# A change to a kernel

A Trainium2 kernel in raw Bass for eight cores. Each change is traced through the code before it is run; then its result is given, and at the end why.

## The inputs

From the reference program:

~~~python
kernel_name = 'mk_early_fusion_d2_tok_img768_r4_0912c6'
~~~

The reference program's inputs, by name, type and shape, before any split over the cores:

~~~text
x: float32 [32, 3, 64, 64]
txt: float32 [32, 77, 192]
L0_tok_W: float32 [192, 768]
L0_tok_b: float32 [192]
L0_attn_qkv_weight: float32 [576, 192]
L0_attn_qkv_bias: float32 [576]
L0_attn_proj_weight: float32 [192, 192]
L0_attn_proj_bias: float32 [192]
L0_ffn_gate_w: float32 [8, 192]
L0_ffn_shared_gate: float32 [2, 768, 192]
L0_ffn_shared_up: float32 [2, 768, 192]
L0_ffn_shared_down: float32 [2, 192, 768]
L0_ffn_routed_gate: float32 [8, 768, 192]
L0_ffn_routed_up: float32 [8, 768, 192]
L0_ffn_routed_down: float32 [8, 192, 768]
L1_attn_W_in: float32 [192, 1548]
L1_attn_conv_w: float32 [4, 1548]
L1_attn_theta_raw: float32 [1, 1, 12, 64, 1]
L1_attn_w_int_raw: float32 [1, 1, 6, 2, 64, 1]
L1_attn_decay_slopes: float32 [12]
L1_attn_score_scale: float32 [12]
L1_attn_score_bias: float32 [12]
L1_attn_phase_scale: float32 [12]
L1_attn_gated_norm_weight: float32 [1536]
L1_attn_W_readout: float32 [12, 128, 384]
L1_attn_W_gate: float32 [192, 1536]
L1_attn_W_out: float32 [2304, 192]
L1_ffn_ln1_g: float32 [192]
L1_ffn_ln1_b: float32 [192]
L1_ffn_qkv_w: float32 [576, 192]
L1_ffn_proj_w: float32 [192, 192]
L1_ffn_proj_b: float32 [192]
L1_ffn_ln2_g: float32 [192]
L1_ffn_ln2_b: float32 [192]
L1_ffn_gate_w: float32 [8, 192]
L1_ffn_gate_b: float32 [8]
L1_ffn_w1: float32 [8, 768, 192]
L1_ffn_b1: float32 [8, 768]
L1_ffn_w2: float32 [8, 192, 768]
L1_ffn_b2: float32 [8, 192]
~~~

## The kernel

This version passes the check below. Parts that the changes do not touch are left out, as marked.

~~~python
from contextlib import ExitStack, contextmanager
import numpy as np
import concourse.bass as bass
from concourse import mybir
F32 = mybir.dt.float32
BF16 = mybir.dt.bfloat16
I32 = mybir.dt.int32
ALU = mybir.AluOpType
ACT = mybir.ActivationFunctionType
X = mybir.AxisListType.X
NCORES = 8
BALL, NP_, NTXT, D = 32, 16, 77, 192
B = BALL // NCORES
L = NP_ + NTXT
T = B * L
TP = 124
TPG = 3
SPG = 4
GT = TP * TPG
G = T // GT
NTILE = T // TP
D1 = D - 128
KP = 768
HEADS, HD = 12, 16
HID, NE = 768, 8
IC = HID // 128
assert GT == SPG * L and G * GT == T and G == 1
class Core:
    def __init__(self, nc, ctx):
        self.nc = nc
        self.cleared = []
        self.stored = nc.alloc_semaphore("stored")
        self.H = self.sb(ctx, "H", [TP, NTILE * D])
        self.x0 = self.sb(ctx, "x0", [128, T])
        self.x1 = self.sb(ctx, "x1", [128, T])
        self.gmax = self.sb(ctx, "gmax", [128, 2])
        self.wmax = self.sb(ctx, "wmax", [128, 2])
        self.ident = self.sb(ctx, "ident", [128, 128])
        self.ones_row = self.sb(ctx, "ones_row", [1, 128])
        self.eps5 = self.sb(ctx, "eps5", [128, 1])
        self.eps6 = self.sb(ctx, "eps6", [128, 1])
        self.eps10 = self.sb(ctx, "eps10", [128, 1])
        self.kbd = self.sb(ctx, "kbd", [128, HEADS // 4, SPG, 4, L])
        self.vo = self.sb(ctx, "vo", [L, SPG, HEADS, HD + 1])
        self.PS = ctx.enter_context(nc.psum_tensor("PS", [128, 8, 512], F32))
    def sb(self, ctx, name, shape, dt=F32):
        return ctx.enter_context(self.nc.sbuf_tensor(name, shape, dt))
    def keep_busy(self, pe, count, bank=7):
        unit = self.ident[:, :].bitcast(BF16)
        for _ in range(count):
            pe.matmul(self.PS[:, bank, 0:256], unit[:, 0:128], unit[:, :], start=True, stop=True)
    def sem(self, ctx, name):
        self.sems.append(self.nc.alloc_semaphore(name))
        return self.sems[-1]
    @contextmanager
    def phase(self, last=False):
        self.sems = []
        with ExitStack() as ctx:
            yield ctx
        if last:
            return
        for sem in self.sems:
            self.nc.gpsimd.sem_clear(sem)
        self.nc.extend_free_semaphores([sem.num for sem in self.cleared])
        self.cleared = self.sems
NTT = 22
TTP = BALL * NTXT // NTT
NPT = BALL * NP_ // 128
NST = NTT + NPT
def rows_of(first, count):
    at = first
    while at < first + count:
        n = min(first + count, (at // TP + 1) * TP) - at
        yield at - first, at % TP, at // TP, n
        at += n
def embed(k, a, loads, mw, aw):
    nc = k.nc
    KC = KP // 128
    with k.phase() as ctx:
        NE_ = BALL * NP_ + D
# ... lines 81 to 87 stand in the diff
        sd, rs, nb = (k.sb(ctx, "em_" + n, [128, NST + NTILE]) for n in ("sd", "rs", "nb"))
        xt = k.sb(ctx, "em_xt", [TP, NTILE, D])
        chunk_in = [k.sem(ctx, f"em_chunk_in{c}") for c in range(KC)]
        text_in = [k.sem(ctx, f"em_text_in{g}") for g in range(4)]
        weight_in = [k.sem(ctx, f"em_weight_in{c}") for c in range(2)]
        fixed_in = k.sem(ctx, "em_fixed_in")
        unit_in = k.sem(ctx, "em_unit_in")
        consts = k.sem(ctx, "em_consts")
        mm = k.sem(ctx, "em_mm")
        ev = k.sem(ctx, "em_ev")
        joined = k.sem(ctx, "em_joined")
        stats = k.sem(ctx, "em_stats")
        aggr = [k.sem(ctx, f"em_aggr{g}") for g in range(6)]
        sd_ready = [k.sem(ctx, f"em_sd_ready{g}") for g in range(6)]
        rs_set = [k.sem(ctx, f"em_rs_set{g}") for g in range(6)]
# ... lines 103 to 109 stand in the diff
        TEXT = (0, 1, 2, 3)
        IMAGE, OWN = 4, 5
# ... lines 112 to 130 stand in the diff
                    text(g)
                    pixels(2 * g)
                    pixels(2 * g + 1)
                sp.dma_start(bp[:, :], a["tok_b"]).then_inc(fixed_in, 16)
                text(TEXT[-1])
                sp.dma_start(k.ident[:, :], a["c_ident"]).then_inc(unit_in, 16)
                for q in range(B):
                    for row, p, t, n in rows_of(q * L + NP_, NTXT):
                        sp.dma_start(k.H[p:p + n, t * D:(t + 1) * D], a["txt"][q, row:row + n, :]).then_inc(joined, 16)
                for c in range(2):
                    sp.dma_start(*aw.loads[c]).then_inc(weight_in[c], 16)
                loads(sp)
# ... lines 143 to 149 stand in the diff
                po.memset(k.kbd[:, :, :, :, :], 0.0)
                for u in range(SPG):
                    po.memset(k.vo[:, u, :, HD:HD + 1], 1.0)
            @block.vector
            def _(v):
                v.memset(k.ones_row[:, :], 1.0).then_inc(consts, 1)
                v.memset(k.eps5[:, :], 1e-5).then_inc(consts, 1)
                v.memset(k.eps6[:, :], 1e-6).then_inc(consts, 1)
# ... lines 158 to 164 stand in the diff
                        v.wait_ge(text_in[g], 16)
                    if g == OWN:
# ... lines 167 to 173 stand in the diff
                    for x in range(lo, hi):
                        v.bn_aggr(mv[0:p, x, :], st[0:p, x, :]).then_inc(aggr[g], 1)
                def scale_of(g):
                    lo, hi, p = groups[g]
                    v.wait_ge(sd_ready[g], 1)
# ... lines 179 to 200 stand in the diff
                spread_of(0)
# ... lines 202 to 224 stand in the diff
                v.tensor_reduce(k.gmax[0:D1, 1:2], k.PS[0:D1, 5, 0:TTP + 128], X, ALU.max)
            @block.tensor
            def _(pe):
                pe.wait_ge(consts, 3)
                for c in range(KC):
                    pe.wait_ge(chunk_in[c], 16)
                    for m in range(NPT):
                        pe.matmul(k.PS[:, m, 0:D], xp[:, c, m * 128:(m + 1) * 128], wp[:, c, :], start=(c == 0), stop=False)
                pe.wait_ge(fixed_in, 16)
# ... lines 234 to 251 stand in the diff
                mw.load_small(act)
                def root(g):
                    lo, hi, p = groups[g]
                    act.wait_ge(aggr[g], hi - lo)
                    act.activation(sd[0:p, lo:hi], mv[0:p, lo:hi, 1], ACT.Sqrt, bias=k.eps5[0:p, :]).then_inc(sd_ready[g], 1)
                def sizes(g):
# ... lines 258 to 274 stand in the diff
                act.preload_act_table_set("natural_log_exp_and_others")
                act.wait_ge(x_turned, 1)
                act.activation(k.x0[:, :], k.PS[:, 6, 0:GT], ACT.Copy)
                act.activation(k.x1[0:D1, :], k.PS[0:D1, 7, 0:GT], ACT.Copy)
class Spread:
    def __init__(self, k, ctx, tag):
        self.st = k.sb(ctx, tag + "st", [TP, NTILE * 6])
        self.mv = k.sb(ctx, tag + "mv", [TP, NTILE * 2])
    def sums(self, v, src, t):
        return v.bn_stats(self.st[:, t * 6:(t + 1) * 6], src[:, t * D:(t + 1) * D])
    def aggregate(self, v, t):
        return v.bn_aggr(self.mv[:, t * 2:t * 2 + 2], self.st[:, t * 6:t * 6 + 6])
class Column:
    def __init__(self, k, ctx, tag, gain):
        self.gain = gain
        self.gb = k.sb(ctx, tag + "gb", [128, 4])
        self.gb_in = k.nc.alloc_semaphore(tag + "gb_in")
    def load(self, sp):
        for n, ap in enumerate(self.gain):
            sp.dma_start(self.gb[0:128, n:n + 1], ap[0:128, :]).then_inc(self.gb_in, 16)
            sp.dma_start(self.gb[0:D1, n + 2:n + 3], ap[128:D, :]).then_inc(self.gb_in, 16)
class Norm:
    def __init__(self, k, ctx, tag, src, xt, keep=None, gain=None, spread=None, column=None, again=False):
        self.k, self.src, self.xt, self.keep, self.gain = k, src, xt, keep, gain
        self.known = spread is not None
        self.spread = spread if self.known else Spread(k, ctx, tag)
        self.st, self.mv = self.spread.st, self.spread.mv
        self.sd = k.sb(ctx, tag + "sd", [TP, NTILE])
        self.rs = k.sb(ctx, tag + "rs", [TP, NTILE])
        self.column = column
        self.again = again
        self.gb = column.gb if column else k.sb(ctx, tag + "gb", [128, 4])
        self.stats = k.sem(ctx, tag + "stats")
        self.aggr = k.sem(ctx, tag + "aggr")
        self.sd_ready = k.sem(ctx, tag + "sd_ready")
        self.rs_ready = k.sem(ctx, tag + "rs_ready")
        self.xt_ready = k.sem(ctx, tag + "xt_ready")
        self.turned = k.sem(ctx, tag + "turned")
        self.gb_in = column.gb_in if column else k.sem(ctx, tag + "gb_in")
        self.x0_ready = k.sem(ctx, tag + "x0_ready")
        self.x1_ready = k.sem(ctx, tag + "x1_ready")
    def load(self, sp):
        if self.gain and not self.column:
            for n, ap in enumerate(self.gain):
                sp.dma_start(self.gb[0:128, n:n + 1], ap[0:128, :]).then_inc(self.gb_in, 16)
                sp.dma_start(self.gb[0:D1, n + 2:n + 3], ap[128:D, :]).then_inc(self.gb_in, 16)
    def vector(self, v, wait=None):
        mv, src = self.mv, self.src
        if not self.known:
            for t in range(NTILE):
                if wait is not None:
                    v.wait_ge(wait, t + 1)
                self.spread.sums(v, src, t).then_inc(self.stats, 1)
            for t in range(NTILE):
                v.wait_ge(self.stats, t + 1)
                self.spread.aggregate(v, t).then_inc(self.aggr, 1)
        v.wait_ge(self.sd_ready, 1)
        v.reciprocal(self.rs[:, :], self.sd[:, :]).then_inc(self.rs_ready, 1)
        v.wait_ge(self.rs_ready, 1)
        for t in range(NTILE):
            dst = self.xt[:, t, :] if self.keep is None else self.keep[:, t * D:(t + 1) * D]
            v.tensor_scalar(dst, src[:, t * D:(t + 1) * D], mv[:, t * 2:t * 2 + 1],
                            self.rs[:, t:t + 1], ALU.subtract, ALU.mult).then_inc(self.xt_ready, 1)
    def tensor(self, pe):
        k = self.k
        for j in range(NTILE):
            pe.wait_ge(self.xt_ready, j + 1)
            pe.transpose(k.PS[:, 0, j * TP:(j + 1) * TP], self.xt[:, j, 0:128], k.ident[0:TP, 0:TP])
            ins = pe.transpose(k.PS[0:D1, 1, j * TP:(j + 1) * TP], self.xt[:, j, 128:D], k.ident[0:TP, 0:TP])
        ins.then_inc(self.turned, 1)
        k.keep_busy(pe, 5)
        self.done(pe)
    def root(self, act):
        if not self.known:
            act.wait_ge(self.aggr, NTILE)
        var = self.mv[:, :].rearrange("p (t s) -> p t s", s=2)[:, :, 1]
        if self.again:
            act.activation(self.sd[:, :], var, ACT.Sqrt, scale=1.0 + 1e-5, bias=self.k.eps10[0:TP, :]).then_inc(self.sd_ready, 1)
            return
        act.activation(self.sd[:, :], var, ACT.Sqrt, bias=self.k.eps5[0:TP, :]).then_inc(self.sd_ready, 1)
    def rows_a(self, act):
# ... lines 356 to 358 left out
        act.wait_ge(self.turned, 1)
        if self.gain:
            act.activation(k.x0[:, :], k.PS[:, 0, 0:GT], ACT.Identity, scale=gb[:, 0:1], bias=gb[:, 1:2]).then_inc(self.x0_ready, 1)
        else:
            act.activation(k.x0[:, :], k.PS[:, 0, 0:GT], ACT.Copy).then_inc(self.x0_ready, 1)
    def rows_b(self, v):
# ... lines 365 to 367 left out
        v.wait_ge(self.turned, 1)
# ... lines 369 to 372 left out
    def done(self, e):
# ... lines 374 to 376 left out
    def __init__(self, k, ctx, tag, w, proj, home=None):
# ... lines 378 to 388 left out
def attention(k, tag, resid, aw, spread, smooth=False, sync_work=None, pool_work=None, twice=None, twice_column=None, setup=None):
# ... lines 390 to 394 left out
    EARLY = 2 * 128
    HALF = 64
    ROWS = (slice(0, HALF), slice(HALF, 128), slice(0, HALF))
    VA = HD + 1
    RING = 4
    with k.phase() as ctx:
# ... lines 401 to 414 left out
        if twice:
            rows = qT[0:TP, 0:2, :].rearrange("p a n -> p (a n)")[:, 0:NTILE * D].rearrange("p (t d) -> p t d", d=D)
            outer = Norm(k, ctx, tag + "no_", k.H, None, keep=resid, spread=spread)
            inner = Norm(k, ctx, tag + "ni_", k.H, rows, gain=twice, spread=spread, column=twice_column, again=True)
        names = ("smooth_ln", "smooth_sum", "smooth_exp", "smooth_cs", "smooth_inv", "smoothed", "x_smoothed",
                 "q_mm", "k_mm", "r_mm", "q_ev", "k_ev_a", "k_ev_v", "v_mm", "v_ev", "s_mm", "q_rest", "mx_ready",
                 "s_free", "p_ready", "p_turned", "pt_ready", "o_mm", "rz_ready", "o_ready", "o_turned", "ot_ready",
                 "y_mm", "y_added", "stats", "rows_set", "ones_set")
        s = {n: k.sem(ctx, tag + n) for n in names}
        SB, KB, RB, TB, TO, OB = (0, 1, 2), 3, 5, (4, 5), 3, (6, 7)
        def after(e, sem, count):
            if count > 0:
                e.wait_ge(s[sem], count)
        def ready(e):
            e.wait_ge(aw.w_in, 16 * (2 if smooth else 4))
        def keys_of(c):
            rows, bank = (ROWS[c], KB) if c < 2 else (slice(HALF, 128), RB)
            return k.PS[rows, bank, 0:GT].rearrange("p (s l) -> p s l", s=SPG)
        def share_of(c, j):
            rows = ROWS[c] if c < 2 else slice(HALF, 128)
# ... lines 435 to 441 left out
        with nc.Block() as block:
# ... lines 443 to 460 left out
            def _(v):
                if inner:
# ... lines 463 to 465 left out
                    inner.done(v)
                if smooth:
# ... lines 468 to 485 left out
                    for part in (slice(0, EARLY), slice(EARLY, WC)):
                        for c, (ww, n) in enumerate(((w0, 128), (w1, D1))):
                            v.tensor_scalar(ww[0:n, part], ww[0:n, part], sm[0:n, 12 + c:13 + c], None, ALU.mult).then_inc(s["smoothed"], 1)
                ready(v)
# ... lines 490 to 496 left out
                def shift(n):
                    h = n % RING
                    v.wait_ge(s["s_mm"], n + 1)
                    v.tensor_reduce(mx[:, h, :], scores_of(n), X, ALU.max).then_inc(s["mx_ready"], 1)
# ... lines 501 to 527 left out
                for j in range(TPG):
# ... lines 529 to 532 left out
                    spread.sums(v, resid, j).then_inc(s["stats"], 1)
                    v.wait_ge(s["stats"], j + 1)
                    spread.aggregate(v, j)
            @block.scalar
            def _(act):
                if inner:
                    inner.root(act)
                    outer.root(act)
                    inner.rows_a(act)
                if smooth:
# ... lines 543 to 549 left out
                    for c, (xx, n) in enumerate(((k.x0, 128), (k.x1, D1))):
                        act.activation(xx[0:n, :], xx[0:n, :], ACT.Copy, scale=sm[0:n, 14 + c:15 + c]).then_inc(s["x_smoothed"], 1)
                if setup:
                    setup_first(act)
                ready(act)
                if not smooth:
                    act.preload_act_table(ACT.Exp)
                def keep_q():
                    act.wait_ge(s["q_mm"], 1)
                    act.activation(qT[:, 0, :], k.PS[:, SB[0], 0:GT], ACT.Copy).then_inc(s["q_ev"], 1)
                def keep_last_q():
                    act.wait_ge(s["r_mm"], 1)
                    act.activation(qT[0:HALF, 2, :], k.PS[0:HALF, RB, 0:GT], ACT.Copy).then_inc(s["q_ev"], 1)
                def keep_k():
                    act.wait_ge(s["k_mm"], 1)
                    for j in range(4):
                        ins = act.activation(kbd[ROWS[0], 0, :, j, :], keys_of(0), ACT.Copy, scale=share_of(0, j))
# ... lines 567 to 571 left out
                def turned_p(n):
                    act.wait_ge(s["p_turned"], n + 1)
                    after(act, "o_mm", n - RING + 1)
                    act.activation(PT[:, n % RING, :, :], k.PS[0:L, TB[n % 2], 0:4 * L].rearrange("p (j l) -> p j l", j=4),
                                   ACT.Copy).then_inc(s["pt_ready"], 1)
                def turned_out(u):
                    act.wait_ge(s["o_turned"], u + 1)
                    act.activation(oT0[:, u * L:(u + 1) * L], k.PS[:, TO, 0:L], ACT.Copy)
                    act.activation(oT1[0:D1, u * L:(u + 1) * L], k.PS[0:D1, TO, L:2 * L], ACT.Copy).then_inc(s["ot_ready"], 1)
# ... lines 581 to 596 left out
            def _(pe):
                if inner:
                    k.keep_busy(pe, 10)
                    inner.tensor(pe)
                else:
                    k.keep_busy(pe, 26)
                ready(pe)
# ... lines 604 to 606 left out
                def block_of(b):
                    wc = slice(b * 128, (b + 1) * 128)
# ... lines 609 to 611 left out
                def values(u):
                    t = slice(u * L, (u + 1) * L)
# ... lines 614 to 628 left out
                def turn(n):
                    after(pe, "pt_ready", n - 1)
                    pe.wait_ge(s["p_ready"], n + 1)
                    for j in range(4):
                        ins = pe.transpose(k.PS[0:L, TB[n % 2], j * L:(j + 1) * L], P[:, n % RING, j, :], k.ident[0:L, 0:L])
                    ins.then_inc(s["p_turned"], 1)
# ... lines 635 to 659 left out
                for n in range(NU):
                    if n + 3 < NU:
                        scores(n + 3)
                    turn(n)
# ... lines 664 to 667 left out
                    if n >= NU - 3:
                        k.keep_busy(pe, 3, SB[0])
                def project(j):
                    pe.wait_ge(s["ot_ready"], ((j + 1) * TP - 1) // L + 1)
                    t = slice(j * TP, (j + 1) * TP)
# ... lines 673 to 677 left out
                k.keep_busy(pe, 3, TB[0])
# ... lines 679 to 684 left out
                k.keep_busy(pe, 10, TB[0])
SLOTS = 3
LOW_AHEAD = 1
class ExpertBuffers:
    def __init__(self, k, ctx, tag, up, down, n_up, gate, gate_b=None):
# ... lines 690 to 723 left out
    def low(self, po, e):
        h = e % SLOTS
        every = slice(0, self.n_up)
# ... lines 727 to 729 left out
        po.tensor_tensor(self.dl[:, h, :], self.fd[:, h, :], self.high(self.fd, h, slice(0, IC * D)), ALU.subtract).then_inc(self.down_low, 1)
def nc_sem(k, name):
    return k.nc.alloc_semaphore(name)
class Router:
    def __init__(self, k, ctx, tag, cw, on_softmax, eb, norm, b2=None, n_cols=NE):
# ... lines 735 to 747 left out
        self.done = 0
# ... lines 749 to 763 left out
    def logits(self, pe):
        k, eb = self.k, self.eb
        pe.wait_ge(eb.gate_in, 16 * eb.n_gate)
        for t in range(NTILE):
            y = k.PS[0:TP, self.BANK, t * NE:(t + 1) * NE]
            c = slice(t * TP, (t + 1) * TP)
            pe.matmul(y, k.x0[:, c], eb.g0[:, :], start=True, stop=False)
            ins = pe.matmul(y, k.x1[0:D1, c], eb.g1[:, :], start=False, stop=True)
            if t < NTILE - 1:
                k.keep_busy(pe, 2, 5)
# ... lines 774 to 785 left out
    def scalar(self, act):
        k, eb = self.k, self.eb
        act.activation(eb.xh[:, :], k.x0[:, :], ACT.Copy).then_inc(self.x_high, 1)
        act.wait_ge(self.norm.x1_ready, 1)
        act.activation(eb.xr[0:D1, :], k.x1[0:D1, :], ACT.Copy).then_inc(self.x_high, 1)
        act.wait_ge(self.l_mm, 1)
        act.activation(self.lg[:, :, :], k.PS[0:TP, self.BANK, 0:NTILE * NE].rearrange("p (t e) -> p t e", e=NE),
                       ACT.Copy).then_inc(self.l_ready, 1)
        act.wait_ge(self.shifted, 1)
        act.activation(self.pr[:, :, :], self.pr[:, :, :], ACT.Exp).then_inc(self.exp_ready, 1)
    def turned_weights(self, act):
        act.wait_ge(self.cw_turned, 1)
        act.activation(self.cwT[:, :], self.k.PS[0:NTILE * NE, self.BANK, 0:TP], ACT.Copy).then_inc(self.cwT_ready, 1)
    def after(self, v, ins):
        self.done += 1
        ins.then_inc(self.step, 1)
        v.wait_ge(self.step, self.done)
    def shift(self, v):
# ... lines 804 to 812 left out
        self.norm.done(v)
# ... lines 814 to 819 left out
        self.after(v, v.tensor_reduce(self.r1[:, 0, :], lg[:, :, :], X, ALU.max))
        v.tensor_tensor(self.pr[:, :, :], lg[:, :, :], self.over(0), ALU.subtract).then_inc(self.shifted, 1)
    def normalise(self, v):
        v.wait_ge(self.exp_ready, 1)
        if self.on_softmax:
            self.after(v, v.tensor_reduce(self.r1[:, 1, :], self.pr[:, :, :], X, ALU.add))
            self.after(v, v.reciprocal(self.r1[:, 2, :], self.r1[:, 1, :]))
            self.after(v, v.tensor_tensor(self.pr[:, :, :], self.pr[:, :, :], self.over(2), ALU.mult))
    def best(self, v, n):
# ... lines 829 to 833 left out
        self.after(v, v.tensor_reduce(self.r1[:, 3, :], src[:, :, :], X, ALU.max))
        self.after(v, v.tensor_tensor(cand[:, :, :], src[:, :, :], self.over(3), ALU.is_equal))
        self.after(v, v.tensor_tensor(cand[:, :, :], cand[:, :, :], self.rank[:, :, :], ALU.mult))
        self.after(v, v.tensor_reduce(self.r1[:, 4, :], cand[:, :, :], X, ALU.max))
        self.after(v, v.tensor_tensor(oh[:, :, :], cand[:, :, :], self.over(4), ALU.is_equal))
    def weights(self, v):
# ... lines 840 to 842 left out
        self.after(v, v.tensor_reduce(r1[:, 5, :], pr[:, :, :], X, ALU.add))
# ... lines 844 to 849 left out
    def add_biases(self, v, t):
        v.wait_ge(self.b_mm, t + 1)
        r = self.k.H[:, t * D:(t + 1) * D]
        v.tensor_tensor(r, self.k.PS[0:TP, self.BANK, 0:D], r, ALU.add).then_inc(self.b_added, 1)
def experts(k, tag, cw, n_exp, eb, gated, on_softmax, src, spread, out=None, gain=None, add_in=False, b1=None, b2=None, sync_more=None,
# ... lines 855 to 858 left out
    NB = 3
# ... lines 860 to 868 left out
    with k.phase(last=out is not None) as ctx:
# ... lines 870 to 872 left out
        hi = k.sb(ctx, tag + "hi", [128, NB, GT], BF16)
        lo = k.sb(ctx, tag + "lo", [128, NB, GT], BF16)
# ... lines 875 to 887 left out
        stats = k.sem(ctx, tag + "stats")
        def after(e, sem, count):
            if count > 0:
                e.wait_ge(sem, count)
        with nc.Block() as block:
            @block.sync
            def _(sp):
# ... lines 895 to 903 left out
                if out is not None:
                    for j in (0, 2):
                        sp.wait_ge(y_added, (n_exp - 1) * TPG + j + 1)
                        sp.dma_start(out[:, j, :], k.H[:, j * D:(j + 1) * D]).then_inc(k.stored, 16)
                    sp.wait_ge(k.stored, 16 * TPG)
            @block.gpsimd
            def _(po):
                if add_in:
                    po.tensor_tensor(k.H[:, :], k.H[:, :], src[:, :], ALU.add).then_inc(added, 1)
# ... lines 913 to 917 left out
            def _(pe):
                def first(e, c):
# ... lines 920 to 931 left out
                    for q in range(NQ):
                        w = slice(q * HID + c * 128, q * HID + (c + 1) * 128)
# ... lines 934 to 941 left out
                def second(e, c):
# ... lines 943 to 947 left out
                    w = slice(c * D, (c + 1) * D)
                    dh = eb.high(fd, h, w)
                    for j in range(TPG):
# ... lines 951 to 953 left out
                        t = slice(j * TP, (j + 1) * TP)
                        pe.matmul(y, hi[:, c % NB, t], dh, start=(c == 0 and j != 1), stop=False)
                        pe.matmul(y, hi[:, c % NB, t], dl[:, h, w], start=False, stop=False)
                        ins = pe.matmul(y, lo[:, c % NB, t], dh, start=False, stop=(c == IC - 1 and j != 0))
# ... lines 958 to 962 left out
                k.keep_busy(pe, 8)
# ... lines 964 to 976 left out
                if out is None:
                    k.keep_busy(pe, 18, GATE[1])
            @block.scalar
            def _(act):
                norm.root(act)
# ... lines 982 to 988 left out
                for e in range(n_exp):
                    for c in range(IC):
# ... lines 991 to 1002 left out
                        act.activation(hi[:, c % NB, :], up_bank(n), ACT.Copy).then_inc(hi_ready, 1)
                if out is None:
                    act.preload_act_table(ACT.Sqrt)
                else:
                    act.wait_ge(y_added, (n_exp - 1) * TPG + 2)
                    act.dma_start(out[:, 1, :], k.H[:, D:2 * D]).then_inc(k.stored, 16)
            @block.vector
            def _(v):
                def add(e, j):
# ... lines 1012 to 1019 left out
                    r = k.H[:, j * D:(j + 1) * D]
# ... lines 1021 to 1024 left out
                for e in range(n_exp):
                    for c in range(IC):
# ... lines 1027 to 1042 left out
                        v.tensor_tensor(lo[:, c % NB, :], up_bank(n), hi[:, c % NB, :], ALU.subtract).then_inc(lo_ready, 1)
                        if e > 0 and 2 <= c < 2 + TPG:
                            add(e - 1, c - 2)
                for j in range(TPG):
                    add(n_exp - 1, j)
                    if out is None and j > 0:
                        v.wait_ge(y_added, (n_exp - 1) * TPG + j)
                        spread.sums(v, k.H, j - 1).then_inc(stats, 1)
                if out is None:
                    v.wait_ge(y_added, n_exp * TPG)
                    spread.sums(v, k.H, TPG - 1).then_inc(stats, 1)
                    for j in range(TPG):
                        v.wait_ge(stats, j + 1)
# ... lines 1056 to 1061 left out
EX = 3 * HH
# ... lines 1063 to 1071 left out
        sb = lambda n, shape: k.sb(ctx, tag + n, shape)
# ... lines 1073 to 1112 left out
def mixer_setup(k, ctx, mw):
    par, hp, tw = mw.par, mw.hp, mw.tw
    s = {n: k.sem(ctx, "mm_" + n) for n in ("par_a", "par_v", "th_v", "tw_a", "par_ready", "tw_ready")}
    def first(act):
        act.wait_ge(mw.small_in, 16 * len(mw.small_loads))
        act.activation(par[:, TH, :], par[:, TH, :], ACT.Exp, scale=-1.0).then_inc(s["par_a"], 1)
        act.activation(par[:, PSA, :], par[:, PSC, :], ACT.Abs).then_inc(s["par_a"], 1)
        act.activation(par[:, STH, :], par[:, PSC, :], ACT.Sign).then_inc(s["par_a"], 1)
        act.activation(hp[:, 3:4], hp[:, 2:3], ACT.Abs).then_inc(s["tw_a"], 1)
# ... lines 1122 to 1152 left out
def memory_mixer(k, tag, mw, spread, sync_work):
# ... lines 1154 to 1156 left out
    with k.phase() as ctx:
        wi0, wi1, wg0, wg1, wr, wo, cwt = mw.wi0, mw.wi1, mw.wg0, mw.wg1, mw.wr, mw.wo, mw.cwt
        par, hp, tw, ones, mean = mw.par, mw.hp, mw.tw, mw.ones, mw.mean
        sb = lambda n, *shape: k.sb(ctx, tag + n, [128, *shape])
# ... lines 1161 to 1176 left out
        norm = Norm(k, ctx, tag + "n_", k.H, yg[0:TP, 0, :, :].rearrange("p a n -> p (a n)")[:, 0:NTILE * D].rearrange("p (t d) -> p t d", d=D),
                    spread=spread)
        gt = k.kbd[:, :, :, :, :].rearrange("p c s j l -> p (c s j l)").rearrange("p (c i n) -> p c i n", c=NKC, i=2)
        names = ("sel_in", "z_mm", "tap_a", "tap_v", "z_taken", "z0_ready", "z_ready", "q_ready", "az_ready", "d_ready",
# ... lines 1181 to 1183 left out
                 "gs_ready", "th_ready", "y_ready", "tile_mm", "h_added", "stats")
        s = {n: k.sem(ctx, tag + n) for n in names}
        ORDER = (1, 2, 3, 4, 5, 0, 6, 7, 8, 9, 10, 11, 12)
        PLACE = {m: i for i, m in enumerate(ORDER)}
# ... lines 1188 to 1193 left out
        EARLY = 4
# ... lines 1195 to 1207 left out
        def after(e, sem, count):
            if count > 0:
                e.wait_ge(s[sem], count)
        def loaded(e):
            e.wait_ge(mw.w_in, 16 * len(mw.loads))
        with nc.Block() as block:
# ... lines 1214 to 1219 left out
            def _(pe):
                k.keep_busy(pe, 10)
                norm.tensor(pe)
                loaded(pe)
                def conv(m):
# ... lines 1225 to 1227 left out
                    if m == 0:
                        for q in range(SPG):
                            wc, t = slice(q * 128, (q + 1) * 128), slice(q * L, (q + 1) * L)
# ... lines 1231 to 1234 left out
                    wc = slice((m + SPG - 1) * 128, (m + SPG) * 128)
                    pe.matmul(conv_out(m), wi0[:, wc], k.x0[:, :], start=True, stop=False)
                    pe.matmul(conv_out(m), wi1[:, wc], k.x1[:, :], start=False, stop=True).then_inc(s["z_mm"], 1)
                def gate(g):
                    after(pe, "g_ready", GBPREV[g] + 1)
                    after(pe, "z_taken", GBTAKEN[g])
                    wc = slice(g * 128, (g + 1) * 128)
# ... lines 1242 to 1267 left out
                def readout(c, q):
# ... lines 1269 to 1275 left out
                    if q == 2:
                        for half in range(2):
                            at = slice(half * EX + 128, half * EX + EX)
                            for part in range(2):
                                for i in range(2):
                                    rows = slice(64 * i, 64 * i + 64)
                                    ins = pe.matmul(k.PS[rows, RO[n % 2] + half, 0:GT], wr[rows, c, part, at],
# ... lines 1283 to 1286 left out
                    for part in range(2):
                        for i in range(2):
                            rows = slice(64 * i, 64 * i + 64)
# ... lines 1290 to 1299 left out
                def out_product(n, j):
# ... lines 1301 to 1304 left out
                    t = slice(j * TP, (j + 1) * TP)
# ... lines 1306 to 1336 left out
                for c in range(NKC):
                    if c + 2 < NKC:
                        spread(c + 2, 0)
                    if c == LAST:
                        early_squares()
                        pe.wait_ge(s["zw_ready"], NKC)
                        k.keep_busy(pe, 16, WB)
# ... lines 1344 to 1351 left out
                k.keep_busy(pe, 8)
# ... lines 1353 to 1360 left out
            def _(act):
                norm.root(act)
# ... lines 1363 to 1365 left out
                def tap(m):
                    act.wait_ge(s["z_mm"], PLACE[m] + 1)
                    act.activation(zdst(m), conv_out(m), ACT.Copy, scale=cwt[:, m, KS - 1:KS]).then_inc(s["tap_a"], 1)
# ... lines 1369 to 1374 left out
                def softplus_start():
# ... lines 1376 to 1378 left out
                    act.activation(sa[:, :], st[:, :], ACT.Abs).then_inc(s["sp_a"], 1)
# ... lines 1380 to 1384 left out
                def size(c):
                    act.wait_ge(s["z_ready"], c + 1)
                    act.activation(dd[:, c, :], zz[:, c, 0, :], ACT.Abs).then_inc(s["az_ready"], 1)
# ... lines 1388 to 1401 left out
                def magnitude(c):
                    act.wait_ge(s["zw_ready"], c + 1)
                    act.activation(zw[:, 1, :], zw[:, 0, :], ACT.Abs).then_inc(s["aw_ready"], 1)
# ... lines 1405 to 1409 left out
                def keep(c, q):
                    n = 3 * c + q
                    act.wait_ge(s["ro_mm"], 2 * n + 2)
                    if q < 2:
                        act.activation((zz, yg)[q][:, c, :, :], read_out(n), ACT.Copy).then_inc(s["kept"], 1)
                        return
                    act.activation(dr[:, c, :, :], read_out(n), ACT.Copy).then_inc(s["kept"], 1)
# ... lines 1417 to 1494 left out
            def _(v):
# ... lines 1496 to 1500 left out
                def taps(m):
                    n = 1 if m == 0 else SPG
                    at = PLACE[m]
                    v.wait_ge(s["tap_a"], at + 1)
                    zs = zdst(m).rearrange("p (s l) -> p s l", s=n)
                    ps = conv_out(m).rearrange("p (s l) -> p s l", s=n)
                    for q in range(1, KS):
                        ins = v.scalar_tensor_tensor(zs[:, :, q:L], ps[:, :, 0:L - q], cwt[:, m, KS - 1 - q:KS - q], zs[:, :, q:L],
                                                     ALU.mult, ALU.add)
                        if q < KS - 1:
                            ins.then_inc(s["tap_v"], 1)
                            v.wait_ge(s["tap_v"], 2 * at + q)
# ... lines 1513 to 1536 left out
                def refine(c):
                    at = c - EARLY
# ... lines 1539 to 1541 left out
                    v.wait_ge(s["late_v"], at + 1)
# ... lines 1543 to 1618 left out
                for j in range(TPG):
                    v.wait_ge(s["tile_mm"], (2, 2, 3)[j])
                    h = k.H[:, j * D:(j + 1) * D]
                    v.scalar_tensor_tensor(h, out_tile(j), rs[0:TP, j:j + 1], h, ALU.mult, ALU.add).then_inc(s["h_added"], 1)
                    v.wait_ge(s["h_added"], j + 1)
                    spread.sums(v, k.H, j).then_inc(s["stats"], 1)
                    v.wait_ge(s["stats"], j + 1)
# ... lines 1626 to 1655 left out
def program(nc, a, out):
    with ExitStack() as ctx:
# ... lines 1658 to 1660 left out
        with ExitStack() as part:
# ... lines 1662 to 1675 left out
            attention(k, "at1_", k.H, aw, spread, smooth=True, sync_work=expert_loads, pool_work=first_low, setup=mw)
            experts(k, "ex1_", cw, NE + 2, eb, True, True, k.H, spread, sync_more=mw.load_part, pool_more=mw.scale,
# ... lines 1678 to 1700 left out
def layout(x):
# ... lines 1702 to 1712 left out
    a["patches"] = x["x"].reshape(BALL, 3, 4, 16, 4, 16).transpose(3, 5, 1, 0, 2, 4).reshape(KP, BALL * NP_)
    a["tokWT"] = x["L0_tok_W"].T
    a["tok_b"] = x["L0_tok_b"].reshape(1, D)
    a["txt"] = x["txt"]
# ... lines 1717 to 1785 left out
def kernel(**inputs):
# ... lines 1787 to 1791 left out
    for core in range(NCORES):
        order = np.roll(np.arange(BALL), -core * B)
        mine = dict(shared)
        own = patches.reshape(KP, BALL, NP_)[:, order].reshape(KP // 128, 128, BALL * NP_)
        mine["emb"] = np.ascontiguousarray(np.concatenate([own, tok_w], axis=2).transpose(1, 0, 2))
        mine["txt"] = np.ascontiguousarray(shared["txt"][order])
# ... lines 1798 to 1802 left out
~~~

## The check

Each version is built for the chip and then run in the instruction-level simulator with its race detector on. The run must end, and the outputs must be finite and agree with the reference within bounds. A version can fail by a data race, a semaphore race, a deadlock, NaN or inf, wrong values, a read of memory that it has not written, or a refusal by the build. The simulator fills memory that was never written with NaN and refuses most reads of bytes that still belong to an earlier tile. The race detector takes semaphore waits and drains, with what follows from them, as order. Queue order serves between TensorE's matmuls and transposes, except in the row-tile case below; on another engine it does not order a compute instruction's write after an earlier compute instruction's read, whatever the distance. It also counts as data races, when nothing orders them, two engines on one PSUM bank and 32-partition quadrant, reads included; two matmuls from different row tiles of one tiling mode into one bank and quadrant; and two Pool instructions in which different Q7 cores both read or both write the same 16 partitions, the cores being counted from each operand's start partition. A wait on an engine's compute instruction covers its earlier compute instructions. Most reads of SBUF or PSUM bytes last written under another tensor's name are refused, padding included.

## Change 1, to the kernel above

~~~diff
--- before.py
+++ after.py
@@ -81,7 +81,8 @@
         emb = mw.wr[:, :, :, :].rearrange("p c i n -> p (c i n)")[:, 0:KC * NE_].rearrange("p (c n) -> p c n", c=KC)
         xp, wp = emb[:, :, 0:BALL * NP_], emb[:, :, BALL * NP_:NE_]
         bp = k.sb(ctx, "bp", [1, D])
-        tok = k.sb(ctx, "tok", [128, NST, D])
+        tok = k.sb(ctx, "tok", [TTP, NTT + 4, D])
+        own = k.sb(ctx, "em_own", [128, D])
         mag = k.sb(ctx, "em_mag", [128, NPT, D])
         st = k.sb(ctx, "em_st", [128, NST + NTILE, 6])
         mv = k.sb(ctx, "em_mv", [128, NST + NTILE, 2])
@@ -103,7 +104,8 @@
         rs_ready = [k.sem(ctx, f"em_rs_ready{g}") for g in range(6)]
         normed = [k.sem(ctx, f"em_normed{g}") for g in range(5)]
         halved = k.sem(ctx, "em_halved")
-        am_ready = k.sem(ctx, "em_am_ready")
+        text_top = k.sem(ctx, "em_text_top")
+        image_top = k.sem(ctx, "em_image_top")
         turned = k.sem(ctx, "em_turned")
         xt_ready = k.sem(ctx, "em_xt_ready")
         x_turned = k.sem(ctx, "em_x_turned")
@@ -112,19 +114,19 @@
         edges = (0, 6, 12, 17, NTT)
         groups = tuple((edges[g], edges[g + 1], TTP) for g in TEXT) + ((NTT, NST, 128), (NST, NST + NTILE, TP))
         n_text = len([1 for q in range(B) for _ in rows_of(q * L + NP_, NTXT)])
+        def slot(x):
+            return x + max(g for g in TEXT if edges[g] <= x)
         def row_of(x):
-            return k.H[:, (x - NST) * D:(x - NST + 1) * D] if x >= NST else tok[0:(TTP if x < NTT else 128), x, :]
-        def size_of(g, tiles):
-            if g == IMAGE:
-                return mag[:, tiles, :]
-            return tok[0:TTP, tiles, :]
+            if x >= NST:
+                return k.H[:, (x - NST) * D:(x - NST + 1) * D]
+            return tok[:, slot(x), :] if x < NTT else k.PS[:, x - NTT, 0:D]
         with nc.Block() as block:
             @block.sync
             def _(sp):
                 txt = a["txt"].rearrange("b l d -> (b l) d").rearrange("(p t) d -> p t d", t=NTT)
                 def text(g):
                     at = slice(edges[g], edges[g + 1])
-                    sp.dma_start(tok[0:TTP, at, :], txt[:, at, :]).then_inc(text_in[g], 16)
+                    sp.dma_start(tok[:, slot(edges[g]):slot(edges[g + 1] - 1) + 1, :], txt[:, at, :]).then_inc(text_in[g], 16)
                 def pixels(c):
                     sp.dma_start(emb[:, c, :], a["emb"][:, c, :]).then_inc(chunk_in[c], 16)
                 for g in TEXT[:-1]:
@@ -143,7 +145,7 @@
                 sp.wait_ge(ev, 1)
                 for q in range(B):
                     for row, p, t, n in rows_of(q * L, NP_):
-                        sp.dma_start(k.H[p:p + n, t * D:(t + 1) * D], tok[q * NP_ + row:q * NP_ + row + n, NTT, :]).then_inc(joined, 16)
+                        sp.dma_start(k.H[p:p + n, t * D:(t + 1) * D], own[q * NP_ + row:q * NP_ + row + n, :]).then_inc(joined, 16)
                 sp.wait_ge(joined, 16 * (n_text + B))
             @block.gpsimd
             def _(po):
@@ -158,7 +160,7 @@
                 v.memset(k.x1[D1:128, :], 0.0).then_inc(consts, 1)
                 v.wait_ge(consts, 4)
                 v.memset(k.x1[D1:D1 + 1, :], 1.0)
-                done = {"stats": 0, "halved": 0}
+                done = {"stats": 0}
                 def spread_of(g):
                     lo, hi, p = groups[g]
                     if g in TEXT:
@@ -167,7 +169,9 @@
                         v.wait_ge(joined, 16 * (n_text + B))
                     for x in range(lo, hi):
                         if g == IMAGE:
-                            v.wait_ge(ev, x - lo + 1)
+                            v.wait_ge(mm, x - lo + 1)
+                            if x == lo:
+                                v.wait_ge(ev, 1)
                         v.bn_stats(st[0:p, x, :], row_of(x)).then_inc(stats, 1)
                     done["stats"] += hi - lo
                     v.wait_ge(stats, done["stats"])
@@ -179,22 +183,17 @@
                     v.reciprocal(rs[0:p, lo:hi], sd[0:p, lo:hi]).then_inc(rs_set[g], 1)
                     v.wait_ge(rs_set[g], 1)
                     v.scalar_tensor_tensor(nb[0:p, lo:hi], mv[0:p, lo:hi, 0], -1.0, rs[0:p, lo:hi], ALU.mult, ALU.mult).then_inc(rs_ready[g], 1)
-                def largest(g):
-                    lo, hi = (0, NPT) if g == IMAGE else groups[g][0:2]
-                    v.wait_ge(normed[g], hi - lo)
-                    if g in TEXT[1:]:
-                        lo -= 1
-                    while hi - lo > 1:
-                        h = (hi - lo) // 2
-                        top = size_of(g, slice(hi - h, hi))
-                        ins = v.tensor_tensor(top, top, size_of(g, slice(lo, lo + h)), ALU.max)
-                        lo += h
-                        if hi - lo > 1 or g in TEXT[:-1]:
-                            ins.then_inc(halved, 1)
-                            done["halved"] += 1
-                            v.wait_ge(halved, done["halved"])
-                    if g in (TEXT[-1], IMAGE):
-                        ins.then_inc(am_ready, 1)
+                def largest_text(g):
+                    lo, hi = slot(edges[g]) - min(g, 1), slot(edges[g + 1] - 1) + 1
+                    v.wait_ge(normed[g], edges[g + 1] - edges[g])
+                    if g > 0:
+                        v.wait_ge(text_top, g)
+                    v.tensor_reduce(tok[:, hi, :], tok[:, lo:hi, :].rearrange("p t d -> p d t"), X, ALU.max).then_inc(text_top, 1)
+                def largest_image():
+                    v.wait_ge(normed[IMAGE], NPT)
+                    v.tensor_tensor(mag[:, 2:4, :], mag[:, 2:4, :], mag[:, 0:2, :], ALU.max).then_inc(halved, 1)
+                    v.wait_ge(halved, 1)
+                    v.tensor_tensor(mag[:, 3, :], mag[:, 3, :], mag[:, 2, :], ALU.max).then_inc(image_top, 1)
                 def largest_weight(c, n):
                     v.wait_ge(weight_in[c], 16)
                     v.tensor_reduce(k.wmax[0:n, c:c + 1], (aw.w0, aw.w1)[c][0:n, :], X, ALU.max, apply_absolute_value=True)
@@ -202,23 +201,23 @@
                 scale_of(0)
                 spread_of(1)
                 scale_of(1)
-                largest(0)
+                largest_text(0)
                 spread_of(2)
                 scale_of(2)
-                largest(1)
+                largest_text(1)
                 spread_of(3)
                 scale_of(3)
-                largest(2)
+                largest_text(2)
                 spread_of(IMAGE)
                 scale_of(IMAGE)
-                largest(3)
+                largest_text(3)
                 spread_of(OWN)
                 largest_weight(0, 128)
                 scale_of(OWN)
                 for t in range(NTILE):
                     v.tensor_scalar(xt[:, t, :], row_of(NST + t), mv[0:TP, NST + t, 0:1], rs[0:TP, NST + t:NST + t + 1],
                                     ALU.subtract, ALU.mult).then_inc(xt_ready, 1)
-                largest(IMAGE)
+                largest_image()
                 largest_weight(1, D1)
                 v.wait_ge(turned, 1)
                 v.tensor_reduce(k.gmax[:, 0:1], k.PS[:, 4, 0:TTP + 128], X, ALU.max)
@@ -234,18 +233,18 @@
                 for m in range(NPT):
                     pe.matmul(k.PS[:, m, 0:D], k.ones_row[:, :], bp[:, :], start=False, stop=True).then_inc(mm, 1)
                 pe.wait_ge(unit_in, 16)
-                def turn(at, tile, p, c):
-                    pe.wait_ge(am_ready, at + 1)
+                def turn(ready, count, tile, p, c):
+                    pe.wait_ge(ready, count)
                     pe.transpose(k.PS[:, 4, c], tile[:, 0:128], k.ident[0:p, 0:p])
                     return pe.transpose(k.PS[0:D1, 5, c], tile[:, 128:D], k.ident[0:p, 0:p])
-                turn(0, tok[0:TTP, NTT - 1, :], TTP, slice(0, TTP))
-                k.keep_busy(pe, 7, 0)
+                turn(text_top, len(TEXT), tok[:, slot(NTT - 1) + 1, :], TTP, slice(0, TTP))
+                k.keep_busy(pe, 7)
                 for j in range(NTILE):
                     pe.wait_ge(xt_ready, j + 1)
                     pe.transpose(k.PS[:, 6, j * TP:(j + 1) * TP], xt[:, j, 0:128], k.ident[0:TP, 0:TP])
                     ins = pe.transpose(k.PS[0:D1, 7, j * TP:(j + 1) * TP], xt[:, j, 128:D], k.ident[0:TP, 0:TP])
                 ins.then_inc(x_turned, 1)
-                turn(1, mag[:, NPT - 1, :], 128, slice(TTP, TTP + 128)).then_inc(turned, 1)
+                turn(image_top, 1, mag[:, NPT - 1, :], 128, slice(TTP, TTP + 128)).then_inc(turned, 1)
                 k.keep_busy(pe, 6, 0)
             @block.scalar
             def _(act):
@@ -258,17 +257,17 @@
                     lo, hi, p = groups[g]
                     act.wait_ge(rs_ready[g], 1)
                     for x in range(lo, hi):
-                        at = x - lo if g == IMAGE else x
-                        act.activation(size_of(g, slice(at, at + 1))[:, 0, :], tok[0:p, x, :], ACT.Abs,
+                        act.activation(mag[:, x - lo, :] if g == IMAGE else row_of(x), row_of(x), ACT.Abs,
                                        scale=rs[0:p, x:x + 1], bias=nb[0:p, x:x + 1]).then_inc(normed[g], 1)
                 act.preload_act_table(ACT.Sqrt)
                 act.wait_ge(consts, 3)
-                for g in TEXT:
+                for g in TEXT[:-1]:
                     root(g)
                     sizes(g)
-                for m in range(NPT):
-                    act.wait_ge(mm, m + 1)
-                    act.activation(tok[:, NTT + m, :], k.PS[:, m, 0:D], ACT.Copy).then_inc(ev, 1)
+                root(TEXT[-1])
+                act.wait_ge(mm, 1)
+                act.activation(own[:, :], k.PS[:, 0, 0:D], ACT.Copy).then_inc(ev, 1)
+                sizes(TEXT[-1])
                 root(IMAGE)
                 sizes(IMAGE)
                 root(OWN)
~~~

### Trace

1. The diff, hunk by hunk.
- Buffers: `tok` becomes [112, 26, 192]. `own` [128, 192] is new.
- Semaphores: `am_ready` becomes `text_top` and `image_top`.
- `slot(x)` is new; `size_of` goes. `row_of` gives tok slots for text and PSUM banks 0-3 for image tiles.
- SP: text DMAs land in shifted slots, and the image rows of `k.H` come from `own`.
- DVE: `spread_of(IMAGE)` waits on `mm`, plus `ev` once. `largest` splits into `largest_text` (one `tensor_reduce`) and `largest_image`.
- PE: `turn` takes a semaphore, a count and a tile. One `keep_busy` moves from bank 0 to its default bank 7.
- ACT: one copy, bank 0 to `own`, replaces four; it sits between `root(3)` and `sizes(3)`. The text Abs runs in place, and the image Abs goes from PSUM to `mag`.

2. Shapes. TTP = 32*77/22 = 112, NPT = 4, NST = 26, edges (0, 6, 12, 17, 22). `slot` maps 0..5 to 0..5, 6..11 to 7..12, 12..16 to 14..18 and 17..21 to 20..24. The free slots are 6, 13, 19 and 25, and the last fits in 26. The old tok held 26*192 floats per partition as well, so the growth is `own`, 768 bytes per partition.

3. Text DMAs. g=0 writes slots 0:6 from 0:6, six tiles. g=1 writes 7:13 from 6:12, six. g=2 writes 14:19 from 12:17, five. g=3 writes 20:25 from 17:22, five. Shapes match, partitions stay on dim 0, and no DMA touches a result slot.

4. `largest_text`. g=0: lo 0, hi 6, reads 0..5 and writes 6. g=1: lo 7-1 = 6, hi 13, reads 6..12 and writes 13. g=2: lo 13, hi 19, writes 19. g=3: lo 19, hi 25, writes 25. Each reads its group's tiles and the former maximum. Is the former maximum visible? The DVE's automatic DRAIN does not make a same-engine read-after-write safe, as the Trainium skill's VectorE page states; `v.wait_ge(text_top, g)` meets the g-th reduction's increment, which supplies the order here. The input and output slots are disjoint, so no in-place overlap arises.

5. The reduction operand. `rearrange("p t d -> p d t")` gives [112, 192, 6 or 7 or 6] with innermost step 192 elements, within the partition. X reduces t, leaving 192 values for `tok[:, hi, :]`. VectorE reduces along the free dimension, so the operand suits the engine.

6. In-place Abs on tok. Could ACT overwrite a tile while `bn_stats` still reads it? DVE waits `stats` to the running total before the aggregates; `root` waits `aggr[g]`; `scale_of` waits `sd_ready[g]` and raises `rs_ready[g]`; `sizes` waits that. The ACT write follows the reads. On the other side, `largest_text` waits `normed[g]` for 6, 6, 5, 5, equal to the increments per group.

7. Image PSUM reads. PE ends bank m with the bias matmul, `.then_inc(mm, 1)`. DVE reads bank x-22 after `mm >= x-lo+1`: bank 0 after 1, bank 3 after 4. PE may still be writing bank m+1, another bank. fp32 PSUM is a legal VectorE input, and 192 elements fit a bank.

8. ACT and DVE on bank 0. Both reading one bank and quadrant counts as a collision. ACT copies bank 0 to `own` after `mm >= 1` and raises `ev`; DVE, at x == lo, also executes `v.wait_ge(ev, 1)` before its first `bn_stats`. The copy is complete first. ACT next reads banks 0-3 in `sizes(IMAGE)`, which follows `rs_ready[4]`, itself after every image `bn_stats`. Banks 1-3 are read by ACT only there. No overlapping pair remains.

9. PE writes to bank 0 later. The first filler used bank 0 and would now meet DVE or ACT reads; it writes bank 7 columns 0:256 instead. Does bank 7 have a reader then? ACT reads it only after `x_turned`, raised after the filler and the transposes that overwrite it, in PE queue order. The transposes use rows from partition 0 (K = 124) and the filler K = 128, so no separate row tiles are indicated. `k.ident` is loaded, since `pe.wait_ge(unit_in, 16)` precedes. The final `keep_busy(pe, 6, 0)` sits behind `turn(image_top, 1, ...)`: `image_top` follows `normed[4] >= 4`, so the last ACT reads of banks 0-3 are done, and the DVE reads precede those.

10. Deadlock. ACT: root/sizes 0-2, root(3), wait mm 1, copy, sizes(3), root(4), sizes(4), root(5). DVE: scale_of(3) needs root(3) only; largest_text(2) needs sizes(2); spread_of(IMAGE) needs mm 4 and ev 1, which ACT gives before it waits `rs_ready[3]`, already given by then. largest_text(3) needs sizes(3), which needs only scale_of(3). root(4) needs aggr[4]; sizes(4) needs scale_of(4). PE reaches mm on loads alone, then waits text_top 4, then xt_ready 1..3, then image_top; DVE supplies them in that order. SP waits `ev` after issuing its loads. No cycle appears.

11. `largest_image`. mag[2:4] takes the maximum with mag[0:2] on identical in-place elements; `halved >= 1` orders it; then mag[3] takes mag[2] and raises `image_top`. PE turns `mag[:, 3, :]`, all 128 partitions written by ACT. `halved` has this one producer and one wait.

12. `own` to H. It is written whole from bank 0, holding the first 128 image rows; the four samples use rows 0..63. Destinations start at rows 0, 93, 186, 279, with 16 rows none crossing 124, 248 or 372, so four DMAs match `n_text + B`. They wait `ev >= 1`. Text goes to other rows of H.

13. The text turn. Slot 25, 112 partitions, `text_top >= 4`, identity 112x112, into columns 0:112 of banks 4 and 5; the image fills 112:240. DVE reads 240 columns after `turned`. Every column is written.

14. Removed names. No printed line still uses `size_of`, `am_ready` or `done["halved"]`. One extra semaphore is added; the total cannot be formed.

15. Forecast. The riskiest new access is DVE's PSUM read of bank 0 beside ACT's copy, closed by `if x == lo: v.wait_ge(ev, 1)`; the next is the bank 0 filler, closed by its move to bank 7. Nothing traced fails, so a pass is expected.

Verdict before the run: it passes the check (chance of passing: 88 in 100).

### Result

The version passed the check. It also gave the right result on a Trainium2 chip.

## Why change 1 passed

A near version failed with a data race:

~~~text
PsumBankConflict: PSUM bank conflict (core 0): PE WRITE(PS) and the earlier Activation READ(PS) both use PSUM bank 0, partitions 0-31, and nothing orders them: the earlier instruction is Activation instruction #30 and engine PE is only synchronized with Activation instructions through #29.
Prior Instruction I-329 : ACT Activation wait:S[em_rs_ready4]>=1 out=[dt.float32@em_mag_set:[[768, 128], [1, 192]]] in=[dt.float32@PS_set:[[4096, 128], [1, 192]], dt.float32@em_nb_set+22:[[29, 128], [1, 1]], dt.float32@em_rs_set+22:[[29, 128], [1, 1]], 0] func=ActivationFunctionType.Abs  update:S[em_normed4]++1
[cut]
~~~

From that version to this one:

~~~diff
--- before.py
+++ after.py
@@ -239,5 +239,5 @@
                     return pe.transpose(k.PS[0:D1, 5, c], tile[:, 128:D], k.ident[0:p, 0:p])
                 turn(text_top, len(TEXT), tok[:, slot(NTT - 1) + 1, :], TTP, slice(0, TTP))
-                k.keep_busy(pe, 7, 0)
+                k.keep_busy(pe, 7)
                 for j in range(NTILE):
                     pe.wait_ge(xt_ready, j + 1)
~~~

The easiest place to break is PSUM bank 0 after the image branch stopped copying to `tok`. ACT's `sizes(IMAGE)` now reads `row_of(x)`, which is `k.PS[:, x - NTT, 0:D]`, so banks 0 to 3 are read late. PE's first filler after the text turn waits only for `text_top` at 4. `largest_text(3)` raises that after `scale_of(IMAGE)`, so it covers `root(IMAGE)`, but not the Abs reads behind it.

The version that passes issues `k.keep_busy(pe, 7)`, which takes the default bank 7. ACT reads bank 7 only after `x_turned`, and PE raises that behind the filler. The final `k.keep_busy(pe, 6, 0)` follows `image_top`, which needs `normed[IMAGE]` at 4, so ACT's reads of banks 0 to 3 are over.

The near version had `k.keep_busy(pe, 7, 0)`. Its message names a PE write and the ACT Abs that reads `PS_set` at offset 0 with `em_nb_set+22`, the first image tile. It says PE is synchronized with ACT only through #29, and the read is #30. The PE line is cut, but the write is this filler's: it is the only line that differs, and with it off bank 0 the version passes. The rule, two engines on one bank and quadrant needing order, is in the check and on the PSUM page. Before the change bank 0 was safe: the four image copies preceded `root(IMAGE)`.

The trace in hindsight. The forecast was right. Step 9 decided it, by moving the filler off bank 0. Two statements are false. Step 9: "would now meet DVE or ACT reads" is wrong for DVE. Its four bank reads in `spread_of(IMAGE)` precede `largest_text(3)` on DVE, whose increment PE awaits, so only ACT's Abs was exposed, as the message shows. Step 10: "PE reaches mm on loads alone" omits `pe.wait_ge(consts, 3)`, met by DVE's memsets; they precede its waits on PE, so no cycle follows. The pass settles the semaphore total, which step 14 left open.

To carry over. When a change makes an engine read PSUM directly where it used to read an SBUF copy, recheck each later PE write to those banks, warm-up matmuls included, for a wait that covers the new reads.
